# A change to a kernel

A Trainium2 kernel in Tile for eight cores. Each change is traced through the code before it is run; then its result is given, and at the end why.

## The inputs

From the reference program:

~~~python
kernel_name = 'mk_xattn_ffn_d1_seqx_r2_866993'
~~~

The reference program's inputs, by name, type and shape, before any split over the cores:

~~~text
x: bfloat16 [8, 512, 512]
ctx_1024: bfloat16 [8, 77, 512]
L0_xattn_Wq: bfloat16 [512, 512]
L0_xattn_bq: bfloat16 [512]
L0_xattn_Wk: bfloat16 [512, 512]
L0_xattn_bk: bfloat16 [512]
L0_xattn_Wv: bfloat16 [512, 512]
L0_xattn_bv: bfloat16 [512]
L0_ffn_W_qkv: bfloat16 [512, 1536]
L0_ffn_b_qkv: bfloat16 [1536]
L0_ffn_W_gate: bfloat16 [512, 8]
L0_ffn_b_gate: bfloat16 [8]
L0_ffn_W_experts: bfloat16 [8, 512, 512]
L0_ffn_b_experts: bfloat16 [8, 512]
~~~

## The kernel

This version passes the check below.

~~~python
import concourse.bass as bass
from concourse import mybir
from concourse.libnrt import (
    PhysicalAddress,
    get_dma_mask_from_physical,
    logical_to_physical_core_id,
)
from concourse.masks import make_identity
BF = mybir.dt.bfloat16
F32 = mybir.dt.float32
ACT = mybir.ActivationFunctionType
OP = mybir.AluOpType
AX = mybir.AxisListType
ENG = mybir.EngineType
GROUP = [list(range(8))]
CORES = ("core_a", "core_b", "hbm")
D, S, E, H, NE = 512, 512, 77, 16, 8
EPS = 1e-5
def input_shard_spec():
    return {"x": (CORES, None, None), "ctx_1024": (CORES, None, None)}
BOUND = 60.0
def fallback(tc, nc, psum, wk, att, q2T, k2T, vaug, blk, ident, scale):
    qm = wk.tile([128, 128], BF, name="fqm", bufs=1)
    mx = wk.tile([128, 1], F32, name="fmx", bufs=1)
    pr = wk.tile([128, S], BF, name="fpr", bufs=1)
    pT = wk.tile([128, 4, 128], BF, name="fpT", bufs=1)
    ri = wk.tile([128, 1], F32, name="fri", bufs=1)
    with tc.For_i(0, 4, 1) as qt, tc.For_i(0, 4, 1) as g:
        for j in range(4):
            sc = psum.tile([128, S], F32, name="fsc", tag="sc")
            tp = psum.tile([128, 4, 128], BF, name="ftp", tag="po0")
            po = psum.tile([128, 33], F32, name="fpo", tag="po1")
            nc.vector.tensor_scalar(qm[:], q2T[:, bass.ds(g, 1), bass.ds(qt * 128, 128)].squeeze(1), blk[:, j : j + 1], None, OP.mult)
            nc.tensor.matmul(sc[:], qm[:], k2T[:, bass.ds(g, 1), :].squeeze(1), start=True, stop=True)
            nc.vector.tensor_reduce(mx[:], sc[:], axis=AX.X, op=OP.max)
            nc.vector.tensor_scalar(mx[:], mx[:], -scale, None, OP.mult)
            nc.scalar.activation(pr[:], sc[:], ACT.Exp, bias=mx[:], scale=scale)
            for kt in range(4):
                nc.tensor.transpose(tp[:, kt, :], pr[:, kt * 128 : (kt + 1) * 128], ident[:])
            nc.vector.tensor_copy(pT[:], tp[:])
            for kt in range(4):
                nc.tensor.matmul(
                    po[:], pT[:, kt, :], vaug[:, kt, bass.ds(g * 4 + j, 1), :].squeeze(1), start=(kt == 0), stop=(kt == 3)
                )
            nc.vector.reciprocal(ri[:], po[:, 32:33])
            nc.vector.tensor_scalar(
                att[:, bass.ds(qt, 1), bass.ds(g * 128 + j * 32, 32)].squeeze(1), po[:, 0:32], ri[:], None, OP.mult
            )
def kernel(tc, ins, outs):
    nc = tc.nc
    out = outs[0]
    x_d = ins["x"][0]
    ext_d = ins["ctx_1024"][0]
    def wt(ap):
        return ap.rearrange("(t p) f -> p t f", p=128)
    with (
        tc.sbuf_pool(name="const", bufs=1) as cst,
        tc.sbuf_pool(name="wts", bufs=1) as wp,
        tc.sbuf_pool(name="act", bufs=1) as ap_,
        tc.sbuf_pool(name="work", bufs=2) as wk,
        tc.sbuf_pool(name="es", bufs=3) as esp,
    ):
        x = ap_.tile([128, 4, D], BF, name="x")
        xr = wt(x_d)
        for t in range(4):
            (nc.scalar if t == 1 else nc.sync).dma_start(out=x[:, t, :], in_=xr[:, t, :])
        wq = wp.tile([128, 4, D], BF, name="wq")
        wkk = wp.tile([128, 4, D], BF, name="wkk")
        ext = wp.tile([E, D], BF, name="ext")
        wv = wp.tile([128, 4, D], BF, name="wv")
        wqkv = wp.tile([128, 4, 3 * D], BF, name="wqkv")
        wg = wp.tile([128, 4, NE], BF, name="wg")
        we = wp.tile([128, NE, 4, D], BF, name="we")
        rows = wp.tile([12, 128], BF, name="rows")
        bvb = cst.tile([128, D], BF, name="bvb")
        bv2b = cst.tile([128, D], BF, name="bv2b")
        bgb = cst.tile([128, NE], BF, name="bgb")
        bex = cst.tile([NE, D], BF, name="bex")
        ident = cst.tile([128, 128], BF, name="ident")
        make_identity(nc, ident[:])
        nc.sync.dma_start(out=wq[:], in_=wt(ins["L0_xattn_Wq"][:, :]))
        nc.gpsimd.dma_start(out=rows[0:4, :], in_=ins["L0_xattn_bq"][:].rearrange("(a b) -> a b", b=128))
        nc.gpsimd.dma_start(out=rows[4:12, :], in_=ins["L0_ffn_b_qkv"][0 : 2 * D].rearrange("(a b) -> a b", b=128))
        nc.sync.dma_start(out=wkk[:], in_=wt(ins["L0_xattn_Wk"][:, :]))
        nc.sync.dma_start(out=ext[:], in_=ext_d)
        nc.sync.dma_start(out=wv[:], in_=wt(ins["L0_xattn_Wv"][:, :]))
        nc.sync.dma_start(out=bvb[:], in_=ins["L0_xattn_bv"][:].partition_broadcast(128))
        nc.sync.dma_start(out=wg[:], in_=wt(ins["L0_ffn_W_gate"][:, :]))
        nc.sync.dma_start(out=bgb[:], in_=ins["L0_ffn_b_gate"][:].partition_broadcast(128))
        wqkv_d = wt(ins["L0_ffn_W_qkv"][:, :])
        for j in (2, 1, 0):
            nc.sync.dma_start(out=wqkv[:, :, j * D : (j + 1) * D], in_=wqkv_d[:, :, j * D : (j + 1) * D])
        nc.sync.dma_start(out=bv2b[:], in_=ins["L0_ffn_b_qkv"][2 * D : 3 * D].partition_broadcast(128))
        nc.sync.dma_start(out=bex[:], in_=ins["L0_ffn_b_experts"][:, :])
        for e in range(NE):
            nc.sync.dma_start(out=we[:, e], in_=wt(ins["L0_ffn_W_experts"][e]))
        zt = cst.tile([128, S], BF, name="zt")
        nc.vector.memset(zt[:], 0.0)
        negh = cst.tile([128, 4], F32, name="negh")
        nc.vector.memset(negh[:], -0.5)
        iota8 = cst.tile([128, NE], F32, name="iota8")
        nc.gpsimd.iota(iota8[:], pattern=[[1, NE]], base=0, channel_multiplier=0, allow_small_or_imprecise_dtypes=True)
        blk = cst.tile([128, 4], F32, name="blk")
        nc.gpsimd.memset(blk[:], 1.0)
        nc.gpsimd.affine_select(
            out=blk[:], in_=blk[:], pattern=[[-32, 4]], base=0, channel_multiplier=1, compare_op=OP.is_ge, fill=0.0
        )
        nc.gpsimd.affine_select(
            out=blk[:], in_=blk[:], pattern=[[32, 4]], base=31, channel_multiplier=-1, compare_op=OP.is_ge, fill=0.0
        )
        ones = cst.tile([128, 1], F32, name="ones")
        nc.gpsimd.memset(ones[:], 1.0)
        vaug = ap_.tile([128, 4, H, 33], BF, name="vaug")
        nc.gpsimd.memset(vaug[:, :, :, 32:33], 1.0)
        dmy = cst.tile([128, 1], F32, name="dmy")
        xb = ap_.tile([128, 4, D], BF, name="xb", tag="xb")
        x1 = ap_.tile([128, 4, D], BF, name="x1")
        h = ap_.tile([128, 4, D], BF, name="h", tag="h")
        hT = ap_.tile([128, 4, S], BF, name="hT")
        h2 = ap_.tile([128, 4, D], BF, name="h2")
        h2T = ap_.tile([128, 4, S], BF, name="h2T")
        x1b = ap_.tile([128, 4, D], BF, name="x1b", tag="xb")
        att = ap_.tile([128, 4, D], BF, name="att", tag="vtok")
        q2T = ap_.tile([128, 4, S], BF, name="q2T", tag="qT")
        k2T = ap_.tile([128, 4, S], BF, name="k2T", tag="h")
        hs = ap_.tile([128, NE, 4, S], BF, name="hs")
        cb = ap_.tile([128, NE, S], BF, name="cb")
        cT = wk.tile([NE, 4, 128], BF, name="cT", bufs=1)
        flag = wk.tile([1, 1], mybir.dt.int32, name="flag", bufs=1)
        with tc.manual_schedule(engines={ENG.PE, ENG.Activation, ENG.DVE, ENG.Pool}):
            with tc.psum_pool(name="psA", bufs=1) as psA:
                def tpt():
                    return psA.tile([128, 4, 128], BF, name="tp", tag="tp", bufs=2)
                def mmt():
                    return psA.tile([128, S], F32, name="mm", tag="mm", bufs=4)
                nc.scalar.activation(dmy[:], negh[:, 0:1], ACT.Exp)
                wu = mmt()
                for i in range(9):
                    nc.tensor.matmul(wu[:], zt[:, :128], zt[:], start=True, stop=True)
                st = wk.tile([128, 4, 6], F32, name="st", bufs=1)
                mv = wk.tile([128, 4, 2], F32, name="mv", bufs=1)
                sd = wk.tile([128, 4], F32, name="sd", bufs=1)
                xm = wk.tile([128, 1], F32, name="xm", bufs=1)
                rs = wk.tile([128, 4], F32, name="rs", bufs=1)
                wkT = wp.tile([128, 4, D], BF, name="wkT")
                extT = wp.tile([128, 4, E], BF, name="extT")
                bT = cst.tile([128, 12], F32, name="bT")
                def bn(t):
                    nc.vector.bn_stats(st[:, t, :], x[:, t, :])
                def agg(t):
                    nc.vector.bn_aggr(mv[:, t, :], st[:, t, :])
                    nc.vector.tensor_scalar(sd[:, t : t + 1], mv[:, t, 1:2], EPS, None, OP.add)
                def rstd(q):
                    nc.gpsimd.tensor_tensor(rs[:, q], sd[:, q], negh[:, q], OP.pow)
                def norm(t):
                    nc.vector.tensor_scalar(
                        h[:, t, :], x[:, t, :], mv[:, t, 0:1], rs[:, t : t + 1], OP.subtract, OP.mult
                    )
                def warm(n):
                    for _ in range(n):
                        nc.tensor.matmul(wu[:], zt[:, :128], zt[:], start=True, stop=True)
                def transp(src, dstT, t, dve=False):
                    tp = tpt()
                    for c in range(4):
                        nc.tensor.transpose(tp[:, c, :], src[:, t, c * 128 : (c + 1) * 128], ident[:])
                    if dve:
                        nc.vector.tensor_copy(dstT[:, :, t * 128 : (t + 1) * 128], tp[:])
                    else:
                        nc.scalar.copy(dstT[:, :, t * 128 : (t + 1) * 128], tp[:])
                def wk_tr(hh):
                    tp = tpt()
                    for a in range(4):
                        nc.tensor.transpose(tp[:, a, :], wkk[:, a, hh * 128 : (hh + 1) * 128], ident[:])
                    nc.scalar.copy(wkT[:, hh, :], tp[:].rearrange("p a b -> p (a b)"))
                bn(0)
                bn(1)
                jk = wk.tile([128, D], BF, name="jk")
                nc.scalar.activation(jk[:], x[:, 3, :], ACT.Copy, accum_out=xm[:])
                agg(0)
                rstd(slice(0, 1))
                bn(2)
                agg(1)
                rstd(slice(1, 2))
                norm(0)
                transp(h, hT, 0)
                nc.vector.tensor_scalar(mv[:, 3, 0:1], xm[:], 1.0 / D, None, OP.mult)
                nc.vector.tensor_scalar(xm[:], xm[:], -1.0 / D, None, OP.mult)
                jk = wk.tile([128, D], BF, name="jk")
                nc.scalar.activation(jk[:], x[:, 3, :], ACT.Square, bias=xm[:], accum_out=mv[:, 3, 1:2])
                agg(2)
                rstd(slice(2, 3))
                norm(1)
                warm(1)
                transp(h, hT, 1)
                nc.vector.tensor_scalar(sd[:, 3:4], mv[:, 3, 1:2], 1.0 / D, EPS, OP.mult, OP.add)
                rstd(slice(3, 4))
                norm(2)
                norm(3)
                warm(1)
                transp(h, hT, 2)
                tpb = psA.tile([128, 12], BF, name="tpb", tag="tp", bufs=2)
                nc.tensor.transpose(tpb[:], rows[:], ident[:12, :12])
                transp(h, hT, 3, dve=True)
                nc.vector.tensor_copy(bT[:], tpb[:])
                kx = wk.tile([128, 4, E], BF, name="kx", bufs=1)
                qT = ap_.tile([128, 4, S], BF, name="qT", tag="qT")
                for c in range(4):
                    pq = mmt()
                    for a in range(4):
                        nc.tensor.matmul(
                            pq[:], wq[:, a, c * 128 : (c + 1) * 128], hT[:, a, :], start=(a == 0), stop=(a == 3)
                        )
                    nc.vector.tensor_scalar(qT[:, c, :], pq[:], bT[:, c : c + 1], None, OP.add)
                    wk_tr(c)
                    if c == 2:
                        tp = tpt()
                        for a in range(4):
                            nc.tensor.transpose(tp[:, a, :E], ext[:, a * 128 : (a + 1) * 128], ident[:E, :E])
                        nc.scalar.copy(extT[:], tp[:, :, :E])
                pk = psA.tile([128, 4, E], F32, name="pk", tag="mm", bufs=4)
                for hh in range(4):
                    for a in range(4):
                        nc.tensor.matmul(
                            pk[:, hh, :], wkk[:, a, hh * 128 : (hh + 1) * 128], extT[:, a, :],
                            start=(a == 0), stop=(a == 3),
                        )
                nc.scalar.copy(kx[:], pk[:])
                vext = wk.tile([E, D], BF, name="vext", bufs=1)
                vtok = ap_.tile([128, 4, D], BF, name="vtok", tag="vtok")
                sself = wk.tile([128, 4], F32, name="sself", bufs=1)
                mx = wk.tile([128, 4], F32, name="mx", bufs=1)
                nm = wk.tile([128, 4], F32, name="nm", bufs=1)
                e0 = wk.tile([128, 4], F32, name="e0", bufs=1)
                ee = wk.tile([128, 4, E], BF, name="ee", bufs=1)
                ssum = wk.tile([128, 4], F32, name="ssum", bufs=1)
                rr = wk.tile([128, 4], F32, name="rr", bufs=1)
                dg = wk.tile([128, 4, 128], BF, name="dg", bufs=1)
                eT = wk.tile([E, 4, 128], BF, name="eT", bufs=1)
                ps_s = [None, None]
                def scores(i):
                    ps_s[i] = psA.tile([128, 2, E], F32, name="ps_s", tag="ss", bufs=2)
                    pps = []
                    for t in (2 * i, 2 * i + 1):
                        pp = mmt()
                        pps.append(pp)
                        for hh in range(4):
                            lw = qT[:, hh, t * 128 : (t + 1) * 128]
                            nc.tensor.matmul(ps_s[i][:, t % 2, :], lw, kx[:, hh, :], start=(hh == 0), stop=(hh == 3))
                            nc.tensor.matmul(pp[:], lw, wkT[:, hh, :], start=(hh == 0), stop=(hh == 3))
                    return pps
                def self_score(t, pp):
                    jk = wk.tile([128, D], BF, name="jk")
                    nc.vector.tensor_tensor_reduce(
                        out=jk[:], in0=pp[:], in1=h[:, t, :], op0=OP.mult, op1=OP.add, scale=1.0, scalar=0.0,
                        accum_out=sself[:, t : t + 1],
                    )
                def softmax(i):
                    q = slice(2 * i, 2 * i + 2)
                    nc.vector.tensor_reduce(mx[:, q], ps_s[i][:], axis=AX.X, op=OP.max)
                    nc.vector.tensor_tensor(mx[:, q], mx[:, q], sself[:, q], OP.max)
                    nc.vector.tensor_tensor(e0[:, q], sself[:, q], mx[:, q], OP.subtract)
                    nc.vector.tensor_scalar(nm[:, q], mx[:, q], -1.0, None, OP.mult)
                    nc.scalar.activation(e0[:, q], e0[:, q], ACT.Exp)
                    for t in (2 * i, 2 * i + 1):
                        nc.scalar.activation(
                            ee[:, t, :], ps_s[i][:, t % 2, :], ACT.Exp, bias=nm[:, t : t + 1],
                            accum_out=ssum[:, t : t + 1],
                        )
                    for t in (2 * i, 2 * i + 1):
                        nc.vector.tensor_scalar(dg[:, t, :], ident[:], e0[:, t : t + 1], None, OP.mult)
                    nc.vector.tensor_tensor(ssum[:, q], ssum[:, q], e0[:, q], OP.add)
                    nc.vector.reciprocal(rr[:, q], ssum[:, q])
                def e_tr(i):
                    tp = tpt()
                    for t in (2 * i, 2 * i + 1):
                        nc.tensor.transpose(tp[:E, t % 2, :], ee[:, t, :], ident[:])
                    nc.vector.tensor_copy(eT[:, 2 * i : 2 * i + 2, :], tp[:E, 0:2, :])
                def v_tok(t):
                    pv = mmt()
                    for a in range(4):
                        nc.tensor.matmul(
                            pv[:], hT[:, a, t * 128 : (t + 1) * 128], wv[:, a, :], start=(a == 0), stop=(a == 3)
                        )
                    nc.scalar.copy(vtok[:, t, :], pv[:])
                xs = wk.tile([128, 4], F32, name="xs", bufs=1)
                sq = wk.tile([128, 4], F32, name="sq", bufs=1)
                lg = wk.tile([128, 4, NE], F32, name="lg", bufs=1)
                for t in range(4):
                    nc.gpsimd.tensor_tensor(xb[:, t, :], x[:, t, :], bvb[:], OP.add)
                def x1_mm(t):
                    px = mmt()
                    nc.tensor.matmul(px[:], dg[:, t, :], vtok[:, t, :], start=True, stop=False)
                    nc.tensor.matmul(px[:], eT[:, t, :], vext[:], start=False, stop=True)
                    return px
                def x1_ev(t, px):
                    nc.vector.scalar_tensor_tensor(
                        x1[:, t, :], px[:], rr[:, t : t + 1], xb[:, t, :], OP.mult, OP.add,
                        accum_out=xs[:, t : t + 1],
                    )
                def x1_stat(t):
                    nc.vector.tensor_scalar(xs[:, t : t + 1], xs[:, t : t + 1], -1.0 / D, None, OP.mult)
                    jk = wk.tile([128, D], BF, name="jk")
                    nc.scalar.activation(
                        jk[:], x1[:, t, :], ACT.Square, bias=xs[:, t : t + 1], accum_out=sq[:, t : t + 1]
                    )
                def x1_var(t):
                    nc.vector.tensor_scalar(sd[:, t : t + 1], sq[:, t : t + 1], 1.0 / D, EPS, OP.mult, OP.add)
                def x1_norm(t):
                    nc.vector.tensor_scalar(
                        h2[:, t, :], x1[:, t, :], xs[:, t : t + 1], rs[:, t : t + 1], OP.add, OP.mult
                    )
                def x1_bn(t):
                    nc.vector.bn_stats(st[:, t, :], x1[:, t, :])
                def x1_bn_norm(t):
                    nc.vector.tensor_scalar(
                        h2[:, t, :], x1[:, t, :], mv[:, t, 0:1], rs[:, t : t + 1], OP.subtract, OP.mult
                    )
                def gate_mm(i):
                    pg = psA.tile([128, 2, NE], F32, name="pg", tag="ss", bufs=2)
                    for t in (2 * i, 2 * i + 1):
                        for a in range(4):
                            nc.tensor.matmul(
                                pg[:, t % 2, :], h2T[:, a, t * 128 : (t + 1) * 128], wg[:, a, :],
                                start=(a == 0), stop=(a == 3),
                            )
                    return pg
                def gate_ev(i, pg):
                    nc.vector.tensor_tensor(
                        lg[:, 2 * i : 2 * i + 2, :], pg[:], bgb[:].unsqueeze(1).to_broadcast([128, 2, NE]), OP.add
                    )
                def v_ops(pool, t, eng):
                    cell = {}
                    def mm(a):
                        if a == 0:
                            cell["pv"] = pool.tile(
                                [128, D], F32, name="pv2", tag="mm" if pool is psA else "pm", bufs=4 if pool is psA else 2
                            )
                        nc.tensor.matmul(
                            cell["pv"][:], h2T[:, a, t * 128 : (t + 1) * 128], wqkv[:, a, 2 * D :],
                            start=(a == 0), stop=(a == 3),
                        )
                        if a == 3:
                            src = cell["pv"][:].rearrange("p (h d) -> p h d", d=32)
                            if eng is nc.scalar:
                                eng.copy(vaug[:, t, :, 0:32], src)
                            else:
                                eng.tensor_copy(vaug[:, t, :, 0:32], src)
                    return [(lambda a=a: mm(a)) for a in range(4)]
                mq = wk.tile([128, 2, 4], F32, name="mq", bufs=1)
                def qk_ops(pool, c, j, lo=0, hi=S):
                    cell = {}
                    def mm(a):
                        if a == 0:
                            cell["pq"] = pool.tile(
                                [128, S], F32, name="pq2", tag="mm" if pool is psA else "pm", bufs=4 if pool is psA else 2
                            )
                        pq = cell["pq"]
                        nc.tensor.matmul(
                            pq[:, lo:hi], wqkv[:, a, j * D + c * 128 : j * D + (c + 1) * 128], h2T[:, a, lo:hi],
                            start=(a == 0), stop=(a == 3),
                        )
                        if a == 3 and pool is not psA:
                            qk_ev(c, j, pq, lo, hi)
                    return cell, [(lambda a=a: mm(a)) for a in range(4)]
                def qk_ev(c, j, pq, lo, hi):
                    nc.vector.tensor_scalar(
                        (q2T, k2T)[j][:, c, lo:hi], pq[:, lo:hi], bT[:, 4 + 4 * j + c : 5 + 4 * j + c], None, OP.add
                    )
                def qk_abs(c, j):
                    nc.vector.tensor_reduce(
                        mq[:, j, c : c + 1], (q2T, k2T)[j][:, c, :], axis=AX.X, op=OP.max, apply_absolute_value=True
                    )
                pp = scores(0)
                self_score(0, pp[0])
                self_score(1, pp[1])
                softmax(0)
                v_tok(0)
                v_tok(1)
                e_tr(0)
                pe_ = mmt()
                for a in range(4):
                    nc.tensor.matmul(pe_[:E, :], extT[:, a, :], wv[:, a, :], start=(a == 0), stop=(a == 3))
                nc.scalar.copy(vext[:], pe_[:E, :])
                px = [x1_mm(0), x1_mm(1)]
                x1_ev(0, px[0])
                x1_stat(0)
                x1_ev(1, px[1])
                x1_bn(1)
                x1_var(0)
                agg(1)
                rstd(slice(0, 2))
                pp = scores(1)
                self_score(2, pp[0])
                x1_norm(0)
                x1_bn_norm(1)
                self_score(3, pp[1])
                softmax(1)
                v_tok(2)
                v_tok(3)
                transp(h2, h2T, 0)
                e_tr(1)
                px = [x1_mm(2), x1_mm(3)]
                x1_ev(2, px[0])
                x1_stat(2)
                x1_ev(3, px[1])
                x1_bn(3)
                x1_var(2)
                agg(3)
                rstd(slice(2, 4))
                transp(h2, h2T, 1)
                pg0 = gate_mm(0)
                for t in range(2):
                    for f in v_ops(psA, t, nc.scalar):
                        f()
                x1_norm(2)
                x1_bn_norm(3)
                halves = []
                for j in (1, 0):
                    cell, fs = qk_ops(psA, 0, j, 0, 256)
                    for f in fs:
                        f()
                    halves.append((j, cell))
                transp(h2, h2T, 2)
                transp(h2, h2T, 3, dve=True)
                for j, cell in halves:
                    qk_ev(0, j, cell["pq"], 0, 256)
                pg1 = gate_mm(1)
                for j in (0, 1):
                    cell, fs = qk_ops(psA, 0, j, 256, 512)
                    for f in fs:
                        f()
                    qk_ev(0, j, cell["pq"], 256, 512)
                gate_ev(0, pg0)
                gate_ev(1, pg1)
                for t in range(4):
                    nc.gpsimd.tensor_tensor(x1b[:, t, :], x1[:, t, :], bv2b[:], OP.add)
            m8 = wk.tile([128, 4, NE], F32, name="m8", bufs=1)
            i8 = wk.tile([128, 4, NE], mybir.dt.uint32, name="i8", bufs=1)
            i8f = wk.tile([128, 4, 2], F32, name="i8f", bufs=1)
            ge = wk.tile([128, 4, NE], F32, name="ge", bufs=1)
            gs = wk.tile([128, 4], F32, name="gs", bufs=1)
            k0 = wk.tile([128, 4, NE], F32, name="k0", bufs=1)
            k1 = wk.tile([128, 4, NE], F32, name="k1", bufs=1)
            comb = wk.tile([128, 4, NE], BF, name="comb", bufs=1)
            for t in range(4):
                nc.vector.max(m8[:, t, :], lg[:, t, :])
            nc.vector.tensor_tensor(ge[:], lg[:], m8[:, :, 0:1].to_broadcast([128, 4, NE]), OP.subtract)
            for t in range(4):
                nc.vector.max_index(i8[:, t, :], m8[:, t, :], lg[:, t, :])
            nc.vector.tensor_copy(i8f[:], i8[:, :, 0:2])
            iob = iota8[:].unsqueeze(1).to_broadcast([128, 4, NE])
            nc.vector.tensor_tensor(k0[:], iob, i8f[:, :, 0:1].to_broadcast([128, 4, NE]), OP.is_equal)
            nc.vector.tensor_tensor(k1[:], iob, i8f[:, :, 1:2].to_broadcast([128, 4, NE]), OP.is_equal)
            nc.vector.tensor_tensor(k0[:], k0[:], k1[:], OP.add)
            def gate_exp():
                nc.scalar.activation(ge[:], ge[:], ACT.Exp)
            def gate_rest(pool):
                nc.vector.tensor_reduce(gs[:], ge[:], axis=AX.X, op=OP.add)
                nc.vector.reciprocal(gs[:], gs[:])
                nc.vector.tensor_tensor(k0[:], k0[:], ge[:], OP.mult)
                nc.vector.tensor_tensor(comb[:], k0[:], gs[:].unsqueeze(2).to_broadcast([128, 4, NE]), OP.mult)
                tp = pool.tile([128, 4, 128], BF, name="ctp", tag="pm", bufs=2)
                for t in range(4):
                    nc.tensor.transpose(tp[:NE, t, :], comb[:, t, :], ident[:])
                nc.vector.tensor_copy(cT[:], tp[:NE])
                cdram = nc.dram_tensor("cdram", [NE, S], BF)
                nc.sync.dma_start(out=cdram[:, :], in_=cT[:].rearrange("e t s -> e (t s)"))
                nc.sync.dma_start(
                    out=cb[:],
                    in_=cdram[:, :].rearrange("e s -> (e s)").partition_broadcast(128).rearrange("p (e s) -> p e s", e=NE),
                )
            def hs_ev(e):
                nc.vector.tensor_tensor(hs[:, e], h2T[:], cb[:, e, :].unsqueeze(1).to_broadcast([128, 4, S]), OP.mult)
            recv = [ap_.tile([128, 8, D], BF, name=f"recv{t}") for t in range(4)]
            stage = [ap_.tile([128, D], BF, name=f"stage{t}") for t in range(4)]
            scale = 1.0 / (32.0**0.5)
            with tc.psum_pool(name="psB", bufs=1, reuse_waits="tile") as psB:
                state = {"pm": {}}
                def moe_pm(t):
                    if t not in state["pm"]:
                        state["pm"][t] = psB.tile([128, D], F32, name="pm", tag="pm", bufs=2)
                    return state["pm"][t]
                def moe_ops(t, lo=0, hi=D):
                    def bias():
                        nc.tensor.matmul(moe_pm(t)[:, lo:hi], cT[:, t, :], bex[:, lo:hi], start=True, stop=False)
                    def mm(e, a):
                        nc.tensor.matmul(
                            moe_pm(t)[:, lo:hi], hs[:, e, a, t * 128 : (t + 1) * 128], we[:, e, a, lo:hi],
                            start=False, stop=(e == NE - 1 and a == 3),
                        )
                    return [bias] + [(lambda e=e, a=a: mm(e, a)) for e in range(NE) for a in range(4)]
                fill = v_ops(psB, 2, nc.vector) + v_ops(psB, 3, nc.vector)
                for c in range(1, 4):
                    for j in (1, 0):
                        fill += qk_ops(psB, c, j)[1]
                fill += moe_ops(0) + [lambda: guard()] + moe_ops(1)
                done = [0]
                def filler(n):
                    for f in fill[done[0] : done[0] + n]:
                        f()
                    done[0] = min(len(fill), done[0] + n)
                def guard():
                    mp = wk.tile([128, 4], F32, name="mp", bufs=1)
                    mp4 = wk.tile([128, 4, 4], F32, name="mp4", bufs=1)
                    nc.vector.tensor_tensor(mp[:], mq[:, 0, :], mq[:, 1, :], OP.mult)
                    nc.vector.tensor_tensor(
                        mp4[:], mp[:].unsqueeze(2).to_broadcast([128, 4, 4]),
                        blk[:].unsqueeze(1).to_broadcast([128, 4, 4]), OP.mult,
                    )
                    pb = psB.tile([1, 16], F32, name="pb", tag="pm", bufs=2)
                    nc.tensor.matmul(pb[:], ones[:], mp4[:].rearrange("p a b -> p (a b)"), start=True, stop=True)
                    fl = wk.tile([1, 1], F32, name="fl", bufs=1)
                    nc.vector.tensor_reduce(fl[:], pb[:], axis=AX.X, op=OP.max)
                    nc.vector.tensor_scalar(flag[:], fl[:], BOUND / scale, None, OP.is_le)
                po = None
                units = [(g, kt) for g in range(4) for kt in range(4)]
                pend = None
                HS = {4: (0,), 5: (1,), 6: (2, 3), 7: (4,), 8: (5,), 9: (6, 7)}
                ABS = {2: 0, 4: 1, 6: 2, 8: 3}
                FILL = [4, 4, 5, 5] + [6] * 12
                def av(g, kt, es, po, j0, j1):
                    for j in range(j0, j1):
                        for qt in range(4):
                            nc.tensor.matmul(
                                po[qt // 2][:, qt % 2, j, :], es[:, j, qt * 128 : (qt + 1) * 128],
                                vaug[:, kt, 4 * g + j, :],
                                start=(kt == 0 and j == 0 and qt % 2 == 0), stop=(kt == 3), skip_group_check=True,
                            )
                def po_ev(g, po):
                    for i in range(2):
                        ri = wk.tile([128, 2, 4], F32, name="ri")
                        nc.vector.reciprocal(ri[:], po[i][:, :, :, 32])
                        nc.vector.tensor_tensor(
                            att[:, 2 * i : 2 * i + 2, g * 128 : (g + 1) * 128].rearrange("p u (j d) -> p u j d", d=32),
                            po[i][:, :, :, 0:32], ri[:].unsqueeze(3).to_broadcast([128, 2, 4, 32]), OP.mult,
                        )
                for r, (g, kt) in enumerate(units):
                    sc = psB.tile([128, 4, S], F32, name="sc", tag="sc")
                    es = esp.tile([128, 4, S], BF, name="es")
                    for j in range(4):
                        nc.tensor.matmul(
                            sc[:, j, :], k2T[32 * j : 32 * j + 32, g, kt * 128 : (kt + 1) * 128],
                            q2T[32 * j : 32 * j + 32, g, :], start=True, stop=True,
                        )
                    for u in range(2):
                        nc.scalar.activation(
                            es[:, 2 * u : 2 * u + 2, :], sc[:, 2 * u : 2 * u + 2, :], ACT.Exp, scale=scale
                        )
                    if r == 0:
                        gate_exp()
                    if pend:
                        av(*pend, 2, 4)
                        if pend[1] == 3:
                            po_ev(pend[0], pend[3])
                    if kt == 0:
                        po = [psB.tile([128, 2, 4, 33], F32, name=f"po{i}", tag=f"po{i}") for i in range(2)]
                    for e in HS.get(r, ()):
                        hs_ev(e)
                    filler(FILL[r])
                    if r == 1:
                        gate_rest(psB)
                    if r in ABS:
                        qk_abs(ABS[r], 0)
                        qk_abs(ABS[r], 1)
                    if r == 15:
                        safe = nc.values_load(
                            flag[:], min_val=0, max_val=1,
                            skip_runtime_bounds_check_because="the flag is the result of a comparison",
                        )
                    av(g, kt, es, po, 0, 2)
                    pend = (g, kt, es, po)
                av(*pend, 2, 4)
                po_ev(pend[0], pend[3])
                with tc.collective(replica_groups=GROUP, shared_outs=[r[:] for r in recv], sems=5) as cc:
                    def send(i, t, lo, hi):
                        nc.vector.tensor_tensor(stage[t][:, lo:hi], moe_pm(t)[:, lo:hi], x1b[:, t, lo:hi], OP.add)
                        rows_t = out[:, t * 128 : (t + 1) * 128, lo:hi].rearrange("r p d -> p r d")
                        for arm in tc.SwitchCoreId([ENG.Pool, ENG.SP], n=256):
                            me = arm.logical % 8
                            dst = logical_to_physical_core_id(arm.logical - me, arm.node_id_4, trn_type="TRN2")
                            if me:
                                pa = PhysicalAddress.from_phys(dst, node_id=arm.node_id_4)
                                cc.remote_dma(
                                    recv[t][:, me, lo:hi], stage[t][:, lo:hi], remote_sem=cc.sems[i], pid=pa.pnc,
                                    routing_id=pa.rid, dma_engine_mask=get_dma_mask_from_physical(arm.pa.phys, dst),
                                )
                            else:
                                cc.wait_entry_barrier(synchronizes=[recv[t][:, :, lo:hi]])
                                n = sum(
                                    get_dma_mask_from_physical(
                                        logical_to_physical_core_id(arm.logical + r, arm.node_id_4, trn_type="TRN2"), dst
                                    ).bit_count()
                                    for r in range(1, 8)
                                )
                                nc.sync.dma_start(out=rows_t[:, 0, :], in_=stage[t][:, lo:hi])
                                cc.wait_inc(cc.sems[i], n, acquire=[recv[t][:, :, lo:hi]])
                                nc.sync.dma_start(out=rows_t[:, 1:, :], in_=recv[t][:, 1:, lo:hi])
                    with tc.If(safe < 1):
                        fallback(tc, nc, psB, wk, att, q2T, k2T, vaug, blk, ident, scale)
                    for t in range(4):
                        nc.gpsimd.tensor_tensor(x1b[:, t, :], att[:, t, :], x1b[:, t, :], OP.add)
                    filler(len(fill))
                    for t in range(4):
                        if t < 2:
                            send(t, t, 0, D)
                        elif t == 2:
                            for f in moe_ops(2):
                                f()
                            send(2, 2, 0, D)
                        else:
                            for k, (lo, hi) in enumerate(((0, D // 2), (D // 2, D))):
                                state["pm"].pop(3, None)
                                for f in moe_ops(3, lo, hi):
                                    f()
                                send(3 + k, 3, lo, hi)
~~~

## The check

Each version is built for the chip and then run in the instruction-level simulator with its race detector on. The run must end, and the outputs must be finite and agree with the reference within bounds. A version can fail by a data race, a semaphore race, a deadlock, NaN or inf, wrong values, a read of memory that it has not written, or a refusal by the build. The simulator fills memory that was never written with NaN and refuses most reads of bytes that still belong to an earlier tile. Tile gives a tile its slot at its first write; tiles of one tag take their slots in the order in which the code first writes them, while other ready work may be reordered; a deadlock over slots is found when the kernel is built. The race detector takes semaphore waits and drains, with what follows from them, as order. Queue order serves between TensorE's matmuls and transposes, except in the row-tile case below; on another engine it does not order a compute instruction's write after an earlier compute instruction's read, whatever the distance. It also counts as data races, when nothing orders them, two engines on one PSUM bank and 32-partition quadrant, reads included; two matmuls from different row tiles of one tiling mode into one bank and quadrant; and two Pool instructions in which different Q7 cores both read or both write the same 16 partitions, the cores being counted from each operand's start partition. A wait on an engine's compute instruction covers its earlier compute instructions. Most reads of SBUF or PSUM bytes last written under another tensor's name are refused, padding included.

## Change 1, to the kernel above

~~~diff
--- before.py
+++ after.py
@@ -173,32 +173,32 @@
                         nc.tensor.transpose(tp[:, a, :], wkk[:, a, hh * 128 : (hh + 1) * 128], ident[:])
                     nc.scalar.copy(wkT[:, hh, :], tp[:].rearrange("p a b -> p (a b)"))
                 bn(0)
-                bn(1)
                 jk = wk.tile([128, D], BF, name="jk")
-                nc.scalar.activation(jk[:], x[:, 3, :], ACT.Copy, accum_out=xm[:])
+                nc.scalar.activation(jk[:], x[:, 1, :], ACT.Copy, accum_out=xm[:])
+                nc.scalar.activation(mv[:, 1, 0:1], xm[:], ACT.Copy, scale=1.0 / D)
+                nc.scalar.activation(xm[:], xm[:], ACT.Copy, scale=-1.0 / D)
+                jk = wk.tile([128, D], BF, name="jk")
+                nc.scalar.activation(jk[:], x[:, 1, :], ACT.Square, bias=xm[:], accum_out=mv[:, 1, 1:2])
+                nc.scalar.activation(sd[:, 1:2], mv[:, 1, 1:2], ACT.Copy, scale=1.0 / D, bias=EPS)
+                bn(2)
                 agg(0)
                 rstd(slice(0, 1))
-                bn(2)
-                agg(1)
-                rstd(slice(1, 2))
+                bn(3)
+                agg(2)
+                rstd(slice(2, 3))
                 norm(0)
                 transp(h, hT, 0)
-                nc.vector.tensor_scalar(mv[:, 3, 0:1], xm[:], 1.0 / D, None, OP.mult)
-                nc.vector.tensor_scalar(xm[:], xm[:], -1.0 / D, None, OP.mult)
-                jk = wk.tile([128, D], BF, name="jk")
-                nc.scalar.activation(jk[:], x[:, 3, :], ACT.Square, bias=xm[:], accum_out=mv[:, 3, 1:2])
-                agg(2)
-                rstd(slice(2, 3))
-                norm(1)
-                warm(1)
-                transp(h, hT, 1)
-                nc.vector.tensor_scalar(sd[:, 3:4], mv[:, 3, 1:2], 1.0 / D, EPS, OP.mult, OP.add)
+                rstd(slice(1, 2))
+                agg(3)
                 rstd(slice(3, 4))
                 norm(2)
+                warm(1)
+                transp(h, hT, 2)
+                norm(1)
+                transp(h, hT, 1)
                 norm(3)
                 warm(1)
-                transp(h, hT, 2)
-                tpb = psA.tile([128, 12], BF, name="tpb", tag="tp", bufs=2)
+                tpb = psA.tile([128, 12], BF, name="tpb", tag="ss", bufs=2)
                 nc.tensor.transpose(tpb[:], rows[:], ident[:12, :12])
                 transp(h, hT, 3, dve=True)
                 nc.vector.tensor_copy(bT[:], tpb[:])
@@ -370,6 +370,10 @@
                     nc.vector.tensor_reduce(
                         mq[:, j, c : c + 1], (q2T, k2T)[j][:, c, :], axis=AX.X, op=OP.max, apply_absolute_value=True
                     )
+                pe_ = mmt()
+                for a in range(4):
+                    nc.tensor.matmul(pe_[:E, :], extT[:, a, :], wv[:, a, :], start=(a == 0), stop=(a == 3))
+                nc.scalar.copy(vext[:], pe_[:E, :])
                 pp = scores(0)
                 self_score(0, pp[0])
                 self_score(1, pp[1])
@@ -377,10 +381,6 @@
                 v_tok(0)
                 v_tok(1)
                 e_tr(0)
-                pe_ = mmt()
-                for a in range(4):
-                    nc.tensor.matmul(pe_[:E, :], extT[:, a, :], wv[:, a, :], start=(a == 0), stop=(a == 3))
-                nc.scalar.copy(vext[:], pe_[:E, :])
                 px = [x1_mm(0), x1_mm(1)]
                 x1_ev(0, px[0])
                 x1_stat(0)
@@ -391,13 +391,18 @@
                 rstd(slice(0, 2))
                 pp = scores(1)
                 self_score(2, pp[0])
+                v_tok(2)
+                self_score(3, pp[1])
                 x1_norm(0)
                 x1_bn_norm(1)
-                self_score(3, pp[1])
+                transp(h2, h2T, 0)
+                transp(h2, h2T, 1)
+                v_tok(3)
                 softmax(1)
-                v_tok(2)
-                v_tok(3)
-                transp(h2, h2T, 0)
+                pg0 = gate_mm(0)
+                vf = v_ops(psA, 0, nc.scalar)
+                for f in vf:
+                    f()
                 e_tr(1)
                 px = [x1_mm(2), x1_mm(3)]
                 x1_ev(2, px[0])
@@ -407,29 +412,29 @@
                 x1_var(2)
                 agg(3)
                 rstd(slice(2, 4))
-                transp(h2, h2T, 1)
-                pg0 = gate_mm(0)
-                for t in range(2):
-                    for f in v_ops(psA, t, nc.scalar):
-                        f()
+                for f in v_ops(psA, 1, nc.scalar):
+                    f()
                 x1_norm(2)
                 x1_bn_norm(3)
                 halves = []
-                for j in (1, 0):
-                    cell, fs = qk_ops(psA, 0, j, 0, 256)
-                    for f in fs:
-                        f()
-                    halves.append((j, cell))
+                for c in range(2):
+                    for j in (1, 0):
+                        cell, fs = qk_ops(psA, c, j, 0, 256)
+                        for f in fs:
+                            f()
+                        halves.append((c, j, cell))
                 transp(h2, h2T, 2)
                 transp(h2, h2T, 3, dve=True)
-                for j, cell in halves:
-                    qk_ev(0, j, cell["pq"], 0, 256)
+                for c, j, cell in halves[:2]:
+                    qk_ev(c, j, cell["pq"], 0, 256)
                 pg1 = gate_mm(1)
                 for j in (0, 1):
                     cell, fs = qk_ops(psA, 0, j, 256, 512)
                     for f in fs:
                         f()
                     qk_ev(0, j, cell["pq"], 256, 512)
+                for c, j, cell in halves[2:]:
+                    qk_ev(c, j, cell["pq"], 0, 256)
                 gate_ev(0, pg0)
                 gate_ev(1, pg1)
                 for t in range(4):
@@ -492,7 +497,7 @@
                 fill = v_ops(psB, 2, nc.vector) + v_ops(psB, 3, nc.vector)
                 for c in range(1, 4):
                     for j in (1, 0):
-                        fill += qk_ops(psB, c, j)[1]
+                        fill += qk_ops(psB, c, j, 256 if c == 1 else 0, S)[1]
                 fill += moe_ops(0) + [lambda: guard()] + moe_ops(1)
                 done = [0]
                 def filler(n):
@@ -516,8 +521,8 @@
                 units = [(g, kt) for g in range(4) for kt in range(4)]
                 pend = None
                 HS = {4: (0,), 5: (1,), 6: (2, 3), 7: (4,), 8: (5,), 9: (6, 7)}
-                ABS = {2: 0, 4: 1, 6: 2, 8: 3}
-                FILL = [4, 4, 5, 5] + [6] * 12
+                ABS = {9: 0, 10: 1, 11: 2, 12: 3}
+                FILL = [5, 5, 6, 6] + [5] * 7 + [6] * 5
                 def av(g, kt, es, po, j0, j1):
                     for j in range(j0, j1):
                         for qt in range(4):
~~~

### Trace

Step 1. The hunks, in diff order.
- Hunk 1: row tile 1 of the first norm gets its statistics on ScalarE (`xm`, `mv[:, 1]`, `sd[:, 1:2]`). Row tile 3 goes to `bn(3)`/`agg(3)`. Norms and transposes run 0, 2, 1, 3. `tpb` moves from PSUM tag "tp" to "ss".
- Hunks 2 and 3: the `pe_`/`vext` block moves ahead of `scores(0)` (tag "mm").
- Hunks 4 and 5: `v_tok(2)`, `v_tok(3)`, both h2 transposes, `gate_mm(0)` and `v_ops` 0 and 1 are re-ordered. The lower-half QK groups are formed for c = 0 and 1, so four "mm" tiles.
- Hunk 6: the psB fill for c = 1 covers columns 256..511 only.
- Hunk 7: `ABS` becomes `{9: 0, 10: 1, 11: 2, 12: 3}`, and `FILL` becomes `[5, 5, 6, 6] + [5] * 7 + [6] * 5`. These move the accesses of `mq`.

Step 2. The first norm. ACT computes sum(x1) into `xm`, writes sum/D to `mv[:, 1, 0:1]`, turns `xm` into -sum/D, and puts sum((x-mean)^2) in `mv[:, 1, 1:2]`. Then `sd[:, 1:2]` = that/D + EPS. Is `bias=EPS` legal with Copy? The Trainium skill, in "ScalarE: Activation LUTs", says scale and bias may be immediates, and all operands here are in SBUF. `rstd(slice(1, 2))` precedes `norm(1)`, and `rstd` for 0, 2 and 3 follows the `agg` of each. `h` and `hT` end with all four row tiles written. Tile orders ACT against DVE and Pool through these tiles. The arithmetic is the same mean and variance.

Step 3. Tag "ss" has two buffers. Its order of first write is `tpb`, `ps_s[0]`, `ps_s[1]`, `pg0`, `pg1`. `ps_s[1]` needs `tpb` freed by `nc.vector.tensor_copy(bT[:], tpb[:])`, which comes much earlier. `pg0` needs `ps_s[0]` freed by the exps of `softmax(0)`, and `pg1` needs `ps_s[1]` freed by `softmax(1)`. Each freeing read stands ahead of the write that needs it. Banks: tp 2 + mm 4 + ss 2 = 8.

Step 4. Tag "mm", four buffers, in order: wu, pq×4, pk, pe_, pp0, pp1, pv0, pv1, px0, px1, pp2, pp3, pv(2), pv(3), pv2(t=0), px2, px3, pv2(t=1), then lower halves (0,1), (0,0), (1,1), (1,0), then the two upper halves of c = 0. Can the four held halves block? The fourth, (1,0), needs pv2(t=1), freed by an ACT copy issued earlier. The fifth tile, upper j = 0, needs half (0,1), freed by `for c, j, cell in halves[:2]`. That loop stands before `gate_mm(1)`, and its DVE work waits only for matmuls already issued. The sixth needs (0,0), freed by the same loop. No cycle forms.

Step 5. Cross-engine order after `scores(1)`. PE runs v_tok(2), transposes 0 and 1, v_tok(3), gate_mm(0), v_ops 0, then `e_tr(1)`. ACT runs the vtok[2] copy, two h2T copies, the vtok[3] copy, the softmax exps and the vaug[0] copy. DVE runs self_score 2 and 3, both norms, then softmax(1). Each producer stands earlier in program order than its consumer. `gate_mm(0)` reads h2T columns 0..255, written by transposes 0 and 1. `vext` is written before `x1_mm(0)`, from `extT` filled at c == 2.

Step 6. q2T/k2T for c = 1: columns 0..255 come from `halves[2:]` and 256..511 from psB `qk_ops(psB, 1, j, 256, S)`. The psB path's `qk_ev` uses the same lo and hi. `k2T` takes the slot of `h`, whose last read is `self_score(3)`; `q2T` takes that of `qT`, last read in `scores(1)`. Both reads come before the first `qk_ev`.

Step 7. The fill list by index. `v_ops` for t = 2 and 3: 0..7. QK for c = 1..3, two j, four ops each: 8..31. `moe_ops(0)`: bias 32, matmuls 33..64. `guard`: 65. `moe_ops(1)`: 66..98. Cumulative counts after each r with the new `FILL`: r0 5, r1 10, r2 16, r3 22, r4 27, r5 32, r6 37, r7 42, r8 47, r9 52, r10 57, r11 63, r12 69, r13 75, r14 81, r15 87.

Step 8. Does each consumer find its data? vaug[2] (0..3) is done in r0 and vaug[3] (4..7) in r1. c = 1 (8..15) is done in r2, before g = 1 at r4. c = 2 (16..23) is done in r4, before r8. c = 3 is done in r5, before r12. MoE expert e uses 33+4e..36+4e: e0 in r6 (hs[0] made at r4), e3 from r8 (made at r6), e5 in r10 (made at r8), e6 and e7 from r11 (made at r9). These hold.

Step 9. Tag "pm" at r1: the filler ends after indices 8 and 9, leaving a QK group open in one buffer. `ctp` then takes the other, freed by the vaug[3] copy. The open group and the transposes are in different banks. The next QK tile in r2 gets the buffer freed by the `cT` copy or by the finished group's eviction. This closes.

Step 10. When does `guard` run against `qk_abs`? Indices 63..68 run in the filler of r = 12, so index 65, `guard`, runs there. The loop body has `filler(FILL[r])` first and only afterwards `if r in ABS: qk_abs(ABS[r], 0)`. At r = 12 the filler therefore calls `guard()` before `qk_abs(3, 0)` and `qk_abs(3, 1)`. Columns 0..2 of `mq` were written at r = 9, 10 and 11. Column 3 of both j has had no writer.

`nc.vector.tensor_tensor(mp[:], mq[:, 0, :], mq[:, 1, :], OP.mult)` reads all four columns.

Step 11. Does anything else write `mq[:, :, 3]` first? `mq` is a `bufs=1` tile under its own name, and its only writer is `qk_abs`. There is no memset. In the old version the counts were 60 after r10 and 66 after r11, so `guard` ran at r11, after ABS at r2, 4, 6 and 8. Could scheduling swap the two? Tile derives dependencies from code order, so the read comes first and the later reduce is a write after it. DVE is also in `manual_schedule`. The read of unwritten bytes happens on every schedule.

Step 12. What follows from the read: if it went through, the simulator's NaN fill would enter `mp`, then `mp4` and the `pb` matmul. The origin is an SBUF read of eight bytes per partition that were never written. On the chip the guard would ignore head group 3 and use stale bytes.

Step 13. Weighing. The norm rewrite, the "ss" move, the "mm" pressure, the c = 1 split and the "pm" sequence all close. The one fault is certain: in the r = 12 filler, `guard` reads `mq[:, :, 3]` ahead of the `qk_abs(3, ·)` of the same trip. The forecast is a read of never-written memory, with a NaN report on the way as the nearest alternative label.

Verdict before the run: it reads memory that it has not written, or goes out of bounds (chance of passing: 4 in 100).

### Result

The version read memory that it had not written, or went out of bounds.

~~~text
concourse.bass_interp.WorkerFailure: Worker process crashed during simulation: 1 (exit code 1), 2 (exit code 1), 3 (exit code 1), 4 (exit code 1), 5 (exit code 1), 6 (exit code 1), 7 (exit code 1), 8 (exit code 1)
Worker 1 raised RuntimeError: Attempt to read data for sbuf tensor mq_351 (id: 67) accessed memory that's partially uninitialized
(The other workers' errors are in this exception's `raised`, and on stderr.)
~~~

## Trying a fix

Step 10 already found it: the message's `mq_351` is `mq`, and "partially uninitialized" is column 3, which `guard` reads at r = 12. Worker 1 reports it. The key `12: 3` in `ABS` is at fault; column 3 must be written by r = 11.

~~~diff
--- before.py
+++ after.py
@@ -522,5 +522,5 @@
                 pend = None
                 HS = {4: (0,), 5: (1,), 6: (2, 3), 7: (4,), 8: (5,), 9: (6, 7)}
-                ABS = {9: 0, 10: 1, 11: 2, 12: 3}
+                ABS = {8: 0, 9: 1, 10: 2, 11: 3}
                 FILL = [5, 5, 6, 6] + [5] * 7 + [6] * 5
                 def av(g, kt, es, po, j0, j1):
~~~

The reduces now follow the fillers of r = 8 to 11, so all four columns of both j stand before `guard` (index 65, r = 12). Their inputs are complete after r = 5, where the count reaches 32. `flag` still precedes the load at r = 15, and no tile or PSUM slot is added. The remaining risk is a second fault hidden behind the crash, in the reordered norm or in the reuse of the "mm" and "pm" slots; the trace and a recount find none. Chance of passing: 93 in 100.

The patched version passed the check.

The pass confirms that `guard` now finds all four columns of `mq` written. The patched version was not run on a chip. The patch cures the fault and keeps the change's `FILL`; it gives up only one trip of the delay that the change gave each pair of reduces. Placing the `if r in ABS:` block before `filler(FILL[r])` would also put column 3 first, since its inputs are complete after r = 5; that was not run.

## Why change 1 failed

The deciding rule, no read of unwritten memory, is the check's. Before the change, `guard` ran in the filler of r = 11, while `ABS` ended at r = 8; that distance protected the read. By the code a chip is harmed too: `flag` would come from leftover bytes for head group 3, so the overflow guard could miss a large score or take the fallback needlessly (not run).

The trace in hindsight. Steps 7, 10 and 11 decided it and hold: the cumulative counts, the order of calls inside the trip, and the lack of another writer. The failing run settles step 13's nearest alternative: the read itself was refused, before any NaN was reported downstream as step 12 sketched. The patched version keeps the norm rewrite, the "ss" move, the split of c = 1 and the new `FILL`, so its pass bears out steps 2 to 9 under the check as a whole, though no run tested those hunks one by one.

To carry over. When a change re-times work through count tables such as `FILL` and `ABS`, sum the counts to the trip where each queued closure runs, and check that every column it reads is written before it, including the order of calls inside that same trip.
